# A change to a kernel

A Trainium2 kernel in raw Bass. Each change is traced through the code before it is run; then its result is given, and at the end why.

## The inputs

From the reference program:

~~~python
kernel_name = 'mk_seq_postln_d1_jaxref_r4_62a1d0'
~~~

The reference program's inputs, by name, type and shape:

~~~text
L0_attn_x: float32 [8, 512, 512]
L0_attn_in_proj_w: float32 [1536, 512]
L0_attn_in_proj_b: float32 [1536]
L0_attn_short_w: float32 [1536, 1, 3]
L0_attn_short_b: float32 [1536]
L0_attn_mlp_w0: float32 [64, 3]
L0_attn_mlp_b0: float32 [64]
L0_attn_sin_freq: float32 [1, 64]
L0_attn_mlp_w1: float32 [64, 64]
L0_attn_mlp_b1: float32 [64]
L0_attn_mlp_w2: float32 [64, 64]
L0_attn_mlp_b2: float32 [64]
L0_attn_mlp_w3: float32 [512, 64]
L0_attn_filter_bias: float32 [512]
L0_attn_out_proj_w: float32 [512, 512]
L0_attn_out_proj_b: float32 [512]
L0_ffn_wq_gate: int32 [1408, 512]
L0_ffn_s_gate: float32 [1408]
L0_ffn_wq_up: int32 [1408, 512]
L0_ffn_s_up: float32 [1408]
L0_ffn_wq_down: int32 [512, 1408]
L0_ffn_s_down: float32 [512]
~~~

## The kernel

This version passes the check below. Parts that the changes do not touch are left out, as marked.

~~~python
from contextlib import ExitStack
import concourse.bass as bass
from concourse import mybir
P = 128
NSEQ, L, D = 8, 512, 512
HID = 1408
TB = L // P
CB = D // P
HB = HID // P
TAPS = 3
ORDER = 64
HALVES = 2 * NSEQ
W = 2 * P
EPS = 1e-5
ZERO_POINT = 128.0
V, X1, X0 = 0, 1, 2
COLS = {V: 2, X1: 1, X0: 0}
MAGIC = 12582912.0
TWO_PI = 6.283185307179586
TWO_PI_HI = 6.28125
PI_BELOW = 3.1415925
LN1, LN2 = 0, 1
# ... lines 23 to 27 left out
ALU = mybir.AluOpType
ACT = mybir.ActivationFunctionType
NFLOAT, NCODE = 18, 35
SLOTS = 6
def unit(n, beat):
    m, q = (n - 4, HB - 2 + beat) if beat < 2 else (n - 3, beat - 2)
    return (m, q) if 0 <= m < HALVES else None
def before(m, q):
    return (m, q - 1) if q else (m - 1, HB - 1)
PAIRS_OF_BEAT = [[(0, 0)], [(0, 1), (0, 2)], [(0, 3)], [(1, 1)], [(1, 2)], [(1, 3)], [(2, 2)], [(2, 3)], [(3, 3)], [], []]
PROJECTION_OF_BEAT = {1: (0, V), 2: (0, X1), 3: (1, V), 4: (1, X1), 5: (0, X0), 6: (1, X0)}
INVERSE_OF_BEAT = {2: 0, 5: 1, 8: 2}
SPECTRUM_OF_BEAT = {0: (0, 1), 3: (2,), 6: (3,)}
def shared(n, beat):
    ips, out, steps = n < HALVES, 0 <= n - 2 < HALVES, []
    if beat == 0 and 0 <= n - 3 < HALVES:
        steps += [("x2t", n - 3, 0), ("x2t", n - 3, 1)]
    if beat in (6, 7) and out:
        steps += [("op", n - 2, beat - 6)]
    if beat in PROJECTION_OF_BEAT and ips:
        steps += [("ip", n, *PROJECTION_OF_BEAT[beat])]
    if beat in (7, 8) and ips:
# ... lines 50 to 52 left out
    if beat in INVERSE_OF_BEAT and 1 <= n <= HALVES:
        steps += [("iv", n - 1, INVERSE_OF_BEAT[beat])]
    if beat in (9, 10) and n > 0 and n % 2 == 1 and n + 1 < HALVES:
        steps += [("xt", (n + 1) // 2, 2 * (beat - 9) + b) for b in range(2)]
    return steps
READER = {"ip": "conv", "iv": "z", "op": "ln1", "tv": "vsplit", "xt": "xsplit", "x2t": "x2split"}
def readers(products):
    steps = []
    for kind, *at in products:
        steps += [(READER[kind], *at)]
        if kind == "ip" and at[2] == X1:
            steps += [("v1", at[0], at[1])]
    return steps
def beat_steps(n, beat):
    convs, out, ffn = 1 <= n <= HALVES, 0 <= n - 2 < HALVES, 0 <= n - 3 < HALVES
    done = 0 <= n - 4 < HALVES
    u = unit(n, beat)
    steps = []
# ... lines 71 to 74 left out
    if beat in SPECTRUM_OF_BEAT and convs:
# ... lines 76 to 104 left out
        steps += [("norm", LN2, n - 4)]
    if beat == 7 and done:
        steps += [("store", n - 4, 0), ("store", n - 4, 1)]
    if beat == 3 and out:
        steps += [("resid", n - 2, 0), ("resid", n - 2, 1)]
    if beat in (7, 8) and out:
        steps += [("stat", LN1, n - 2, beat - 7)]
    if beat == 8 and out:
# ... lines 113 to 115 left out
    if beat in (9, 10):
        steps += readers([p for p in shared(n, beat) if p[0] == "xt"])
    for i, ready in enumerate((1, 4, 7, 9)):
        if beat == ready and convs:
            steps += [("psplit", n - 1, i)]
    if beat == 9 and n % 2 == 1 and n + 1 < HALVES:
        steps += [("xload", (n + 1) // 2, tb) for tb in (2, 3)]
    if beat == 10 and n % 2 == 1 and n + 3 < HALVES:
        steps += [("xload", (n + 3) // 2, tb) for tb in (0, 1)]
    return steps
def setup_steps(n, beat):
    steps = []
    if n == 0:
        steps += [("stage", k) for k in {1: (2, 3), 2: (4, 5), 3: (6, 7), 4: (8,), 5: (9, 10), 6: (11, 12), 7: (13, 14),
                                         8: (15, 16), 9: (17,)}.get(beat, ())]
        steps += {1: [("net", 1)], 2: [("net", 2)], 3: [("kmm", d) for d in range(TB)],
                  5: [("spec", 0, 0), ("spec", 0, 1)], 6: [("spec", 1, 0), ("spec", 1, 1)],
                  7: [("spec", 2, 0), ("spec", 2, 1)], 9: [("spec", 3, 0), ("spec", 3, 1)]}.get(beat, [])
    if n in (1, 2):
        k = 2 * (11 * (n - 1) + beat - 2)
        steps += [("code", c) for c in (k, k + 1) if 0 <= c < NCODE]
    return steps
def program():
    steps = [("xt", 0, 0), ("xt", 0, 1), ("xsplit", 0, 0), ("xsplit", 0, 1), ("stage", 0), ("xt", 0, 2), ("xt", 0, 3),
             ("xsplit", 0, 2), ("xsplit", 0, 3), ("stage", 1), ("net", 0)]
    for n in range(HALVES + 4):
        for beat in range(HB):
            steps += beat_steps(n, beat) + setup_steps(n, beat)
    return steps
def count(steps, *kinds):
    return {s: k for k, s in enumerate(s for s in steps if s[0] in kinds)}
def build(nc, x, win, wout, wg, wu, wd, fwd, shifted, inv, decay, z_pos, w0, w1, w2, w3, net_cols, fbias,
          conv_w, conv_cols, gate_cols, up_cols, down_row, out_row, identity, out):
    ctx = ExitStack()
    with ctx:
        def sb(name, shape, dt):
            return ctx.enter_context(nc.sbuf_tensor(name, shape, dt))
        def sem(name):
            return ctx.enter_context(nc.semaphore(name))
        steps = program()
        use = count(steps, "xt", "ip", "tv", "iv", "op", "x2t")
        convs = count(steps, "conv")
        made = count(steps, "mul", "ln2")
        temp = {s: k for k, s in enumerate(s for s in steps if s[0] == "ln2" or s[0] == "mul" and (s[2] or s[4]))}
        win_hi, win_lo = (sb(f"win_{n}", [P, CB, 3 * D], F32R) for n in ("hi", "lo"))
        wout_hi, wout_lo = (sb(f"wout_{n}", [P, CB, D], F32R) for n in ("hi", "lo"))
        wg_sb, wu_sb = (sb(f"w{n}_sb", [P, CB, HID], BF16) for n in "gu")
        wd_sb = sb("wd_sb", [P, 3, D], F32R)
        fwd_hi, fwd_lo = (sb(f"fwd_{n}", [P, 2 * P], F32R) for n in ("hi", "lo"))
        inv_hi, inv_lo = (sb(f"inv_{n}", [P, 2, P], F32R) for n in ("hi", "lo"))
        filt = sb("filt", [P, TB, 2, D], F32)
        ident = sb("ident", [P, P], F32)
        down_scale = sb("down_scale", [P, D], F32)
        out_bias = sb("out_bias", [P, D], F32)
        taps = sb("taps", [P, 12, TAPS], F32)
        in_out_bias = sb("in_out_bias", [P, 2, 12], F32)
        conv_bias = sb("conv_bias", [P, TAPS, 12], F32)
        gate_scale, up_scale = (sb(f"{n}_scale", [P, HB], F32) for n in ("gate", "up"))
        net = sb("net", [ORDER, 4], F32)
        small_w = sb("small_w", [ORDER, 3, ORDER], F32)
        minus_half = sb("minus_half", [P, 2], F32)
        xstage = sb("xstage", [P, 2, D], F32)
        xT_hi, xT_lo = (sb(f"xT_{n}", [P, CB, L], F32R) for n in ("hi", "lo"))
        cv = sb("cv", [P, 2, L], F32)
        cx1 = sb("cx1", [P, L], F32)
        cx0 = sb("cx0", [P, CB, L], F32)
        vT_hi, vT_lo = (sb(f"vT_{n}", [P, TB, W], F32R) for n in ("hi", "lo"))
        acc = sb("acc", [P, TB, 2, W], F32)
        acc_hi, acc_lo = (sb(f"acc_{n}", [P, 2, 2, W], F32R) for n in ("hi", "lo"))
        tmp = sb("tmp", [P, 4, 2, W], F32)
        za_hi, za_lo = (sb(f"za_{n}", [P, 2, L], F32R) for n in ("hi", "lo"))
        zb_hi, zb_lo = (sb(f"zb_{n}", [P, 2, 2, P], F32R) for n in ("hi", "lo"))
        x2 = sb("x2", [P, SLOTS, D], F32)
        x2T_hi, x2T_lo = (sb(f"x2T_{n}", [P, CB, L], F16) for n in ("hi", "lo"))
        hid = sb("hid", [P, 2, W], F32)
        hid_hi, hid_lo = (sb(f"hid_{n}", [P, 2, W], F32R) for n in ("hi", "lo"))
        stats = sb("stats", [P, 2, 2, 6], F32)
        moments = sb("moments", [P, 2, 2, 2], F32)
        var_eps, rstd, shift = (sb(n, [P, 2, 2], F32) for n in ("var_eps", "rstd", "shift"))
        gate_up = [ctx.enter_context(nc.psum_tensor(f"gate_up{n}", [P, 2, W], F32)) for n in range(2)]
        down = [ctx.enter_context(nc.psum_tensor(f"down{n}", [P, D], F32)) for n in range(2)]
        spectrum = [ctx.enter_context(nc.psum_tensor(f"spectrum{n}", [P, 2, W], F32)) for n in range(2)]
        bank = [ctx.enter_context(nc.psum_tensor(f"bank{n}", [P, D], F32)) for n in range(2)]
        wd_scratch = nc.dram_tensor("wd_scratch", (HID, D), F32).ap()
# ... lines 200 to 204 left out
        x_in = [sem(f"x_in{n}") for n in range(TB)]
        res_in = [sem(f"res_in{n}") for n in range(SLOTS)]
        stored = [sem(f"stored{n}") for n in range(SLOTS)]
        stage_hi, stage_used, code_done = sem("stage_hi"), sem("stage_used"), sem("code_done")
        bias_step, half_set = sem("bias_step"), sem("half_set")
        net_mm, net_step, net_sin = sem("net_mm"), sem("net_step"), sem("net_sin")
        k_mm, k_done, filt_mm, filt_done = sem("k_mm"), sem("k_done"), sem("filt_mm"), sem("filt_done")
        bank_ready, spectrum_ready = sem("bank_ready"), sem("spectrum_ready")
        gate_up_ready, down_done = sem("gate_up_ready"), sem("down_done")
        bank_read, made_done = sem("bank_read"), sem("made_done")
        temp_added = sem("temp_added")
        x_hi_done = sem("x_hi_done")
        tap2_done, tap1_done, v1_done = sem("tap2_done"), sem("tap1_done"), sem("v1_done")
        v_hi_done, acc_hi_done, acc_lo_done = sem("v_hi_done"), sem("acc_hi_done"), sem("acc_lo_done")
        z_hi_done, z_lo_done = sem("z_hi_done"), sem("z_lo_done")
        res_biased, x2_hi_done = sem("res_biased"), sem("x2_hi_done")
        silu_done, h_done, h_hi_done, h_lo_done = sem("silu_done"), sem("h_done"), sem("h_hi_done"), sem("h_lo_done")
        ln_stat, ln_mean, ln_var, ln_rstd, ln_shift, ln_done = (
            [sem(f"ln{w}_{n}") for w in (1, 2)] for n in ("stat", "mean", "var", "rstd", "shift", "done"))
        def f32(ap):
            return ap.bitcast(F32)
        def flat(ap):
            return ap.rearrange("p a b -> p (a b)")
        def rows(kb):
            return slice(kb * P, (kb + 1) * P)
        floats = []
# ... lines 231 to 235 left out
                    floats.append((src, win_hi[:, kb:kb + 2, cs], win_lo[:, kb:kb + 2, cs]))
            if h == 0:
                floats.append((fwd, fwd_hi[:, :], fwd_lo[:, :]))
        floats.append((inv, flat(inv_hi[:, :, :]), flat(inv_lo[:, :, :])))
        for kb in range(CB):
            floats.append((wout[rows(kb), :], wout_hi[:, kb, :], wout_lo[:, kb, :]))
        def float_slot(k):
            src, hi, _ = floats[k]
            if len(src.shape) == 3:
                return x2[:, k % 4, :].rearrange("p (a c) -> p a c", a=2)
            return x2[:, k % 4, :src.shape[-1]]
        codes, down_code = [], {}
        for a in range(0, HID, D):
# ... lines 249 to 256 left out
        saves_before = [[sum(codes[c][2] is None for c in range(n, k, 4)) for k in range(NCODE + 1)] for n in range(4)]
        assert len(floats) == NFLOAT and len(codes) == NCODE
        gate_codes = {0: down_code[0], 4: down_code[4], 8: down_code[8]}
        fwd_shifted = x2T_hi[:, :, :].bitcast(F32)
        filter_k = acc[:, :, :, :].rearrange("p d r c -> p d (r c)")
        arg = flat(tmp[:ORDER, 0, :, :]).rearrange("p (a b) -> p a b", a=4)
        turns = flat(tmp[:ORDER, 1, :, :]).rearrange("p (a b) -> p a b", a=4)
        def temp_of(step):
            return tmp[:, temp[step] % 4, :, :]
        def z_of(n, i):
            if n % 2 == 0:
                return za_hi[:, :, rows(i)], za_lo[:, :, rows(i)]
            return zb_hi[:, i % 2, :, :], zb_lo[:, i % 2, :, :]
        def x_tile(s, tb):
            return x2[:, 2 + tb, :] if s == 0 and tb >= 2 else xstage[:, tb % 2, :]
        def slot_of(m, b):
            return (2 * m + b) % SLOTS, (2 * m + b) // SLOTS
        def pair_block(m, b):
            return 2 * (m % 2) + b
        block = ctx.enter_context(nc.Block())
        @block.sync
        def _(sp):
            def load_x(s, tb):
                if s and tb >= 2:
                    sp.wait_ge(bank_ready, use["xt", s, tb - 2] + 1)
                elif s > 1:
                    sp.wait_ge(bank_ready, use["xt", s - 1, tb + 2] + 1)
                elif s:
                    sp.wait_ge(bank_ready, use["xt", 0, tb] + 1)
                row = (s * TB + tb) * P
                sp.dma_start(x_tile(s, tb), x[row:row + P, :]).then_inc(x_in[tb], 16)
            def load_float(k):
                if k >= 4:
                    sp.wait_ge(stage_used, k - 3)
                sp.dma_start(float_slot(k), floats[k][0]).then_inc(staged[k % 4], 16)
            def load_code(k):
                src, cols, _ = codes[k]
                n = k % 4
                if n >= 2 and k < 4:
                    sp.wait_ge(bank_ready, use["xt", 0, n] + 1)
                elif k >= 4 and codes[k - 4][2] is None:
                    sp.wait_ge(wd_saved[n], 16 * saves_before[n][k])
                elif k >= 4:
                    sp.wait_ge(code_done, k - 3)
                sp.dma_start(code_slots[n][:, :cols].bitcast(I32), src).then_inc(code_in[n], 16)
            def load_down(index):
                j, n = index % HB, index % 3
                if index < HB:
                    sp.wait_ge(wd_saved[down_code[j] % 4], 16 * saves_before[down_code[j] % 4][down_code[j] + 1])
                if index >= 3:
                    sp.wait_ge(down_done, index - 2)
                sp.dma_start(f32(wd_sb[:, n, :]), wd_scratch[rows(j), :]).then_inc(wd_in[n], 16)
# ... lines 309 to 314 left out
            sp.dma_start(small_w[:, 1, :], w1).then_inc(consts_in, 16)
            sp.dma_start(small_w[:, 2, :], w2).then_inc(consts_in, 16)
            for k in range(2, 7):
                load_float(k)
            sp.dma_start(fwd_shifted[:, 0, :], fwd).then_inc(decay_in, 16)
            sp.dma_start(fwd_shifted[:, 1, :], shifted).then_inc(decay_in, 16)
            for k in range(7, NFLOAT):
                load_float(k)
            for tb in range(2):
                load_x(1, tb)
            sp.wait_ge(k_mm, TB)
            sp.dma_start(down_scale[:, :], down_row).then_inc(late_in, 16)
            sp.dma_start(out_bias[:, :], out_row).then_inc(late_in, 16)
            for k in range(4):
                load_code(k)
            for kind, *at in steps:
# ... lines 331 to 340 left out
                elif kind == "store":
                    m, b = at
                    slot, _ = slot_of(m, b)
                    sp.wait_ge(ln_done[LN2], 2 * m + b + 1)
                    row = (2 * m + b) * P
                    sp.dma_start(out[row:row + P, :], x2[:, slot, :]).then_inc(stored[slot], 16)
                elif kind == "resid":
                    m, b = at
                    slot, past = slot_of(m, b)
                    if past:
                        sp.wait_ge(stored[slot], 16 * past)
                    elif m == 2:
                        sp.wait_ge(code_done, NCODE)
                        sp.wait_ge(wd_saved[2], 16 * saves_before[2][NCODE])
                        sp.wait_ge(wd_saved[3], 16 * saves_before[3][NCODE])
                    row = (2 * m + b) * P
# ... lines 357 to 360 left out
        def _(act):
            A = nc.scalar.activation
# ... lines 363 to 374 left out
            for kind, *at in steps:
# ... lines 376 to 397 left out
                elif kind == "xsplit":
                    s, tb = at
                    k = use["xt", s, tb]
                    act.wait_ge(bank_ready, k + 1)
                    src = bank[k % 2][:, :].rearrange("p (c t) -> p c t", c=CB)
                    A(xT_hi[:, :, rows(tb)], src, ACT.Copy).then_inc(x_hi_done, 1)
                elif kind == "conv":
                    n, c, t = at
                    q = COLS[t] * CB + 2 * (n % 2) + c
                    k = use["ip", n, c, t]
                    act.wait_ge(bank_ready, k + 1)
                    if t == V and n > 0:
                        act.wait_ge(bank_ready, use["tv", n - 1, 1] + 1)
                    elif t == X1:
                        act.wait_ge(v1_done, 2 * n + c)
                    elif t == X0 and n >= 2:
                        act.wait_ge(z_lo_done, TB * (n - 1))
                    dst = (cv[:, c, :], cx1[:, :], cx0[:, 2 * (n % 2) + c, :])[t]
                    for a, b in ((0, 1), (1, 2), (2, L)):
                        last = A(dst[:, a:b], bank[k % 2][:, a:b], ACT.Identity, scale=taps[:, q, 2:3],
                                 bias=conv_bias[:, min(a, 2), q:q + 1])
                    last.then_inc(tap2_done, 1)
                elif kind == "vsplit":
                    n, jp = at
                    k = use["tv", n, jp]
                    act.wait_ge(bank_ready, k + 1)
                    if n > 0:
                        act.wait_ge(spectrum_ready, TB * (n - 1) + 2 * jp + 2)
                    A(flat(vT_hi[:, 2 * jp:2 * jp + 2, :]), bank[k % 2][:, :], ACT.Copy).then_inc(v_hi_done, 1)
                elif kind == "psplit":
                    n, i = at
                    act.wait_ge(temp_added, temp["mul", n, i, i, 1] + 1)
                    if 4 * n + i >= 2:
                        act.wait_ge(bank_ready, use["iv", n - (i < 2), (i + 2) % 4] + 1)
                    A(acc_hi[:, i % 2, :, :], acc[:, i, :, :], ACT.Copy).then_inc(acc_hi_done, 1)
                elif kind == "z":
                    n, i = at
                    act.wait_ge(bank_read, use["iv", n, i] + 1)
                    s, h = n // 2, n % 2
                    if h == 0 and s > 0:
                        act.wait_ge(bank_ready, use["op", 2 * (s - 1) + i // 2, i % 2] + 1)
                    elif h == 1 and i >= 2:
                        act.wait_ge(bank_ready, use["op", 2 * s, i - 2] + 1)
                    elif h == 1 and s > 0:
                        act.wait_ge(bank_ready, use["op", 2 * s - 1, i] + 1)
                    A(z_of(n, i)[0], cx0[:, 2 * h:2 * h + 2, rows(i)], ACT.Copy).then_inc(z_hi_done, 1)
                elif kind == "norm":
# ... lines 445 to 473 left out
        def _(pool):
            G = nc.gpsimd
            G.memset(minus_half[:, :], -0.5).then_inc(half_set, 1)
            for kind, *at in steps:
                if kind == "v1":
                    n, c = at
                    pool.wait_ge(bank_read, use["ip", n, c, X1] + 1)
                    G.tensor_tensor(cv[:, c, :], cv[:, c, :], cx1[:, :], ALU.mult).then_inc(v1_done, 1)
                elif kind == "acc":
                    n, j, i, part = at
                    first, second = ("mul", n, j, i, 0), ("mul", n, j, i, 1)
                    if part == 0 and j:
                        pool.wait_ge(made_done, made[first] + 1)
                        pool.wait_ge(temp_added, temp["mul", n, j - 1, i, 1] + 1)
                        G.tensor_tensor(acc[:, i, :, :], acc[:, i, :, :], temp_of(first), ALU.add).then_inc(temp_added, 1)
                    elif part:
                        pool.wait_ge(made_done, made[second] + 1)
                        if j:
                            pool.wait_ge(temp_added, temp[first] + 1)
                        t = temp_of(second)
                        G.tensor_tensor(acc[:, i, 0, :], acc[:, i, 0, :], t[:, 1, :], ALU.subtract)
                        G.tensor_tensor(acc[:, i, 1, :], acc[:, i, 1, :], t[:, 0, :], ALU.add).then_inc(temp_added, 1)
                elif kind == "psplit":
                    n, i = at
                    pool.wait_ge(acc_hi_done, TB * n + i + 1)
                    G.tensor_tensor(acc_lo[:, i % 2, :, :], acc[:, i, :, :], f32(acc_hi[:, i % 2, :, :]), ALU.subtract)\
                     .then_inc(acc_lo_done, 1)
                elif kind == "z":
                    n, i = at
                    h = n % 2
                    hi, lo = z_of(n, i)
                    pool.wait_ge(z_hi_done, TB * n + i + 1)
                    G.tensor_tensor(lo, cx0[:, 2 * h:2 * h + 2, rows(i)], f32(hi), ALU.subtract).then_inc(z_lo_done, 1)
                elif kind == "resid":
                    m, b = at
                    slot, past = slot_of(m, b)
                    pool.wait_ge(res_in[slot], 16 * (past + 1))
                    if m == 0:
                        pool.wait_ge(late_in, 32)
                    G.tensor_tensor(x2[:, slot, :], x2[:, slot, :], out_bias[:, :], ALU.add).then_inc(res_biased, 1)
                elif kind == "x2add":
                    m, b = at
                    slot, _ = slot_of(m, b)
                    pool.wait_ge(made_done, made["ln2", m, b] + 1)
                    G.tensor_tensor(x2[:, slot, :], x2[:, slot, :], flat(temp_of(("ln2", m, b))), ALU.add).then_inc(temp_added, 1)
                elif kind == "var":
                    w, m = at
                    pool.wait_ge(ln_var[w], m + 1)
                    pool.wait_ge(ln_done[w], 2 * m)
                    G.tensor_tensor(rstd[:, w, :], var_eps[:, w, :], minus_half[:, :], ALU.pow).then_inc(ln_rstd[w], 1)
        @block.vector
        def _(dve):
            Vv = nc.vector
            TT, STT, TS = Vv.tensor_tensor, Vv.scalar_tensor_tensor, Vv.tensor_scalar
            dve.wait_ge(taps_in, 80)
            done = 0
            for row, tap, base in ((0, 2, in_out_bias[:, 1, :]), (1, 1, conv_bias[:, 0, :]), (2, 0, conv_bias[:, 1, :])):
                TT(conv_bias[:, row, :], in_out_bias[:, 0, :], taps[:, :, tap], ALU.mult).then_inc(bias_step, 1)
                dve.wait_ge(bias_step, done + 1)
                TT(conv_bias[:, row, :], conv_bias[:, row, :], base, ALU.add).then_inc(bias_step, 1)
                dve.wait_ge(bias_step, done + 2)
                done += 2
            for kind, *at in steps:
                if kind == "stage":
                    k, = at
                    dve.wait_ge(stage_hi, k + 1)
                    _, hi, lo = floats[k]
                    TT(lo, float_slot(k), f32(hi), ALU.subtract).then_inc(stage_used, 1)
                elif kind == "net":
                    layer, = at
# ... lines 544 to 568 left out
                elif kind == "xsplit":
                    s, tb = at
                    k = use["xt", s, tb]
                    dve.wait_ge(x_hi_done, TB * s + tb + 1)
                    src = bank[k % 2][:, :].rearrange("p (c t) -> p c t", c=CB)
                    TT(xT_lo[:, :, rows(tb)], src, f32(xT_hi[:, :, rows(tb)]), ALU.subtract).then_inc(bank_read, 1)
                elif kind == "conv":
                    n, c, t = at
                    q = COLS[t] * CB + 2 * (n % 2) + c
                    k = use["ip", n, c, t]
                    number = convs["conv", n, c, t]
                    src = bank[k % 2]
                    dst = (cv[:, c, :], cx1[:, :], cx0[:, 2 * (n % 2) + c, :])[t]
                    dve.wait_ge(tap2_done, number + 1)
                    STT(out=dst[:, 1:], in0=src[:, :L - 1], scalar=taps[:, q, 1:2], in1=dst[:, 1:],
                        op0=ALU.mult, op1=ALU.add).then_inc(tap1_done, 1)
                    dve.wait_ge(tap1_done, number + 1)
                    STT(out=dst[:, 2:], in0=src[:, :L - 2], scalar=taps[:, q, 0:1], in1=dst[:, 2:],
                        op0=ALU.mult, op1=ALU.add).then_inc(bank_read, 1)
                elif kind == "vsplit":
                    n, jp = at
                    k = use["tv", n, jp]
                    dve.wait_ge(v_hi_done, 2 * n + jp + 1)
                    TT(flat(vT_lo[:, 2 * jp:2 * jp + 2, :]), bank[k % 2][:, :], f32(flat(vT_hi[:, 2 * jp:2 * jp + 2, :])),
                       ALU.subtract).then_inc(bank_read, 1)
                elif kind == "mul":
                    n, j, i, part = at
# ... lines 596 to 608 left out
                    k_part = filt[:, i - j, part:part + 1, h * W:(h + 1) * W].to_broadcast([P, 2, W])
                    TT(dst, spectrum[j % 2][:, :, :], k_part, ALU.mult).then_inc(made_done, 1)
                elif kind == "z":
                    n, i = at
                    h = n % 2
                    k = use["iv", n, i]
                    dve.wait_ge(bank_ready, k + 1)
                    dve.wait_ge(bank_read, use["ip", n, 1, X0] + 1)
                    y = cx0[:, 2 * h:2 * h + 2, rows(i)]
                    TT(y, bank[k % 2][:, :W].rearrange("p (c t) -> p c t", c=2), y, ALU.mult).then_inc(bank_read, 1)
                elif kind == "ln1":
                    m, b = at
                    k = use["op", m, b]
                    slot, _ = slot_of(m, b)
                    dve.wait_ge(bank_ready, k + 1)
                    dve.wait_ge(res_biased, 2 * m + b + 1)
                    TT(x2[:, slot, :], bank[k % 2][:, :], x2[:, slot, :], ALU.add).then_inc(bank_read, 1)
                elif kind == "ln2":
                    m, b = at
# ... lines 628 to 631 left out
                    dve.wait_ge(temp_added, temp[step] - 3)
                    TT(flat(temp_of(step)), down[b][:, :], down_scale[:, :], ALU.mult).then_inc(made_done, 1)
                elif kind == "stat":
                    w, m, b = at
                    if w == LN1:
                        dve.wait_ge(bank_read, use["op", m, b] + 1)
                    else:
                        dve.wait_ge(temp_added, temp["ln2", m, b] + 1)
                    Vv.bn_stats(stats[:, w, b, :], x2[:, slot_of(m, b)[0], :]).then_inc(ln_stat[w], 1)
                elif kind == "var":
                    w, m = at
# ... lines 643 to 675 left out
        def _(pe):
            mm = nc.tensor.matmul
            def three(out_ap, terms):
                last, n = None, len(terms)
                for k, (ah, al, bh, bl) in enumerate(terms):
                    mm(out_ap, ah, bh, start=k == 0, stop=False)
                    mm(out_ap, ah, bl, start=False, stop=False)
                    last = mm(out_ap, al, bh, start=False, stop=k == n - 1)
                return last
            def free_bank(k):
                if k >= 2:
                    pe.wait_ge(bank_read, k - 1)
                return bank[k % 2]
            pe.wait_ge(taps_in, 80)
            for kind, *at in steps:
                if kind == "net":
                    layer, = at
                    pe.wait_ge(net_sin, layer) if layer else pe.wait_ge(consts_in, 96)
                    rhs = down_scale[:3, :] if layer == 0 else flat(arg)
                    lhsT = small_w[:3, 0, :] if layer == 0 else small_w[:, layer, :]
# ... lines 696 to 715 left out
                elif kind == "ip":
# ... lines 717 to 719 left out
                    if n < 2:
                        pe.wait_ge(stage_used, (0, 7)[n] + 2 * t + 2)
                    if n % 2 == 0 and (c, t) == (0, V):
                        pe.wait_ge(bank_read, use["xt", n // 2, TB - 1] + 1)
                    at0 = COLS[t] * D + (2 * (n % 2) + c) * P
                    cs = slice(at0, at0 + P)
                    three(dst[:, :], [(win_hi[:, kb, cs], win_lo[:, kb, cs], xT_hi[:, kb, :], xT_lo[:, kb, :])
                                      for kb in range(CB)]).then_inc(bank_ready, 1)
                elif kind == "xt":
                    s, tb = at
                    k = use["xt", s, tb]
                    dst = free_bank(k)
                    pe.wait_ge(x_in[tb], 16 * (s + 1))
                    for c in range(CB):
                        last = nc.tensor.transpose(dst[:, rows(c)], x_tile(s, tb)[:, rows(c)], ident[:, :])
                    last.then_inc(bank_ready, 1)
                elif kind == "tv":
                    n, jp = at
                    k = use["tv", n, jp]
                    dst = free_bank(k)
                    pe.wait_ge(v1_done, 2 * n + 2)
                    for j in range(2):
                        for c in range(2):
                            last = nc.tensor.transpose(dst[:, (2 * j + c) * P:(2 * j + c + 1) * P], cv[:, c, rows(2 * jp + j)],
                                                       ident[:, :])
                    last.then_inc(bank_ready, 1)
                elif kind == "fw":
                    n, j = at
                    k = TB * n + j
                    pe.wait_ge(bank_read, use["tv", n, j // 2] + 1)
                    if k >= 2:
                        pe.wait_ge(made_done, made["mul", n - (j < 2), (j + 2) % 4, 3, 1] + 1)
                    elif k == 0:
                        pe.wait_ge(filt_done, 2 * TB)
                        pe.wait_ge(stage_used, 7)
                    for r in range(2):
                        last = three(spectrum[k % 2][:, r, :], [(fwd_hi[:, rows(r)], fwd_lo[:, rows(r)], vT_hi[:, j, :],
                                                                 vT_lo[:, j, :])])
                    last.then_inc(spectrum_ready, 1)
                elif kind == "iv":
                    n, i = at
                    k = use["iv", n, i]
                    dst = free_bank(k)
                    pe.wait_ge(acc_lo_done, TB * n + i + 1)
                    if k == use["iv", 0, 0]:
                        pe.wait_ge(stage_used, 14)
                    for c in range(2):
                        cs = rows(c)
                        last = three(dst[:, cs], [(acc_hi[:, i % 2, r, cs], acc_lo[:, i % 2, r, cs], inv_hi[:, r, :],
                                                   inv_lo[:, r, :]) for r in range(2)])
                    last.then_inc(bank_ready, 1)
                elif kind == "op":
                    m, b = at
                    k = use["op", m, b]
                    dst = free_bank(k)
                    tb, s = pair_block(m, b), m // 2
                    pe.wait_ge(z_lo_done, TB * (2 * s + 1) + tb + 1)
                    if m == 0:
                        pe.wait_ge(stage_used, NFLOAT)
# ... lines 779 to 783 left out
                elif kind == "x2t":
# ... lines 785 to 788 left out
                    for c in range(CB):
                        last = nc.tensor.transpose(dst[:, rows(c)], x2[:, slot_of(m, b)[0], rows(c)], ident[:, :])
                    last.then_inc(bank_ready, 1)
                elif kind == "gu":
                    m, q = at
                    k = HB * m + q
                    if q == 0:
                        pe.wait_ge(bank_read, use["x2t", m, 1] + 1)
                    if m == 0 and q in gate_codes:
                        pe.wait_ge(code_done, gate_codes[q])
                    if k >= 2:
                        pe.wait_ge(h_done, k - 1)
                    ts = slice((m % 2) * W, (m % 2 + 1) * W)
                    for part, w in enumerate((wg_sb, wu_sb)):
# ... lines 803 to 827 left out
    inv = np.concatenate([cos.T / P, -sin.T / P], axis=1)
# ... lines 829 to 838 left out
    def columns(v, n):
        return v.reshape(n, P).T
# ... lines 841 to 853 left out
ORDER_OF_ARGUMENTS = ["x", "win", "wout", "wg", "wu", "wd", "fwd", "shifted", "inv", "decay", "z_pos", "w0", "w1", "w2",
                      "w3", "net_cols", "fbias", "conv_w", "conv_cols", "gate_cols", "up_cols", "down_row", "out_row",
                      "identity"]
def kernel(**inputs):
    import concourse.bacc as _bacc
    from concourse import mybir as _mybir
    from concourse.bass_utils import run_bass_kernel_spmd as _run
    arrays = {**shape_constants(), **layouts(inputs)}
    nc = _bacc.Bacc("TRN2", target_bir_lowering=False, num_devices=1, dynamic_dma_scratch_size=1024)
    args = [nc.dram_tensor(f"in_{n}", arrays[n].shape, _mybir.dt.from_np(arrays[n].dtype), kind="ExternalInput").ap()
            for n in ORDER_OF_ARGUMENTS]
    out = nc.dram_tensor("out", (NSEQ * L, D), _mybir.dt.float32, kind="ExternalOutput").ap()
    build(nc, *args, out)
    r = _run(nc, [{f"in_{n}": arrays[n] for n in ORDER_OF_ARGUMENTS}], core_ids=[0])
    return r.results[0]["out"].reshape(NSEQ, L, D)
~~~

## The check

Each version is built for the chip and then run in the instruction-level simulator with its race detector on. The run must end, and the outputs must be finite and agree with the reference within bounds. A version can fail by a data race, a semaphore race, a deadlock, NaN or inf, wrong values, a read of memory that it has not written, or a refusal by the build. The simulator fills memory that was never written with NaN and refuses most reads of bytes that still belong to an earlier tile.

## Change 1, to the kernel above

~~~diff
--- before.py
+++ after.py
@@ -59,6 +59,7 @@
 def readers(products):
     steps = []
     for kind, *at in products:
+        steps += [("ylow", *at)] if kind == "iv" else []
         steps += [(READER[kind], *at)]
         if kind == "ip" and at[2] == X1:
             steps += [("v1", at[0], at[1])]
@@ -105,8 +106,10 @@
         steps += [("norm", LN2, n - 4)]
     if beat == 7 and done:
         steps += [("store", n - 4, 0), ("store", n - 4, 1)]
-    if beat == 3 and out:
-        steps += [("resid", n - 2, 0), ("resid", n - 2, 1)]
+    if beat == 9 and 0 <= n - 1 < HALVES:
+        steps += [("residload", n - 1, 0), ("residload", n - 1, 1)]
+    if beat == 10 and 0 <= n - 1 < HALVES:
+        steps += [("resid", n - 1, 0), ("resid", n - 1, 1)]
     if beat in (7, 8) and out:
         steps += [("stat", LN1, n - 2, beat - 7)]
     if beat == 8 and out:
@@ -118,10 +121,8 @@
     for i, ready in enumerate((1, 4, 7, 9)):
         if beat == ready and convs:
             steps += [("psplit", n - 1, i)]
-    if beat == 9 and n % 2 == 1 and n + 1 < HALVES:
-        steps += [("xload", (n + 1) // 2, tb) for tb in (2, 3)]
-    if beat == 10 and n % 2 == 1 and n + 3 < HALVES:
-        steps += [("xload", (n + 3) // 2, tb) for tb in (0, 1)]
+    if beat in (6, 8) and n % 2 == 1 and n + 1 < HALVES:
+        steps += [("xload", (n + 1) // 2, tb) for tb in ((1, ) if beat == 6 else (0, 2, 3))]
     return steps
 def setup_steps(n, beat):
     steps = []
@@ -162,20 +163,18 @@
         wg_sb, wu_sb = (sb(f"w{n}_sb", [P, CB, HID], BF16) for n in "gu")
         wd_sb = sb("wd_sb", [P, 3, D], F32R)
         fwd_hi, fwd_lo = (sb(f"fwd_{n}", [P, 2 * P], F32R) for n in ("hi", "lo"))
-        inv_hi, inv_lo = (sb(f"inv_{n}", [P, 2, P], F32R) for n in ("hi", "lo"))
+        inv_parts = sb("inv_parts", [P, 2, 2, P], F32R)
         filt = sb("filt", [P, TB, 2, D], F32)
         ident = sb("ident", [P, P], F32)
         down_scale = sb("down_scale", [P, D], F32)
         out_bias = sb("out_bias", [P, D], F32)
         taps = sb("taps", [P, 12, TAPS], F32)
         in_out_bias = sb("in_out_bias", [P, 2, 12], F32)
-        conv_bias = sb("conv_bias", [P, TAPS, 12], F32)
         gate_scale, up_scale = (sb(f"{n}_scale", [P, HB], F32) for n in ("gate", "up"))
         net = sb("net", [ORDER, 4], F32)
-        small_w = sb("small_w", [ORDER, 3, ORDER], F32)
         minus_half = sb("minus_half", [P, 2], F32)
-        xstage = sb("xstage", [P, 2, D], F32)
         xT_hi, xT_lo = (sb(f"xT_{n}", [P, CB, L], F32R) for n in ("hi", "lo"))
+        u = sb("u", [P, 2, TAPS - 1 + L], F32)
         cv = sb("cv", [P, 2, L], F32)
         cx1 = sb("cx1", [P, L], F32)
         cx0 = sb("cx0", [P, CB, L], F32)
@@ -188,6 +187,7 @@
         x2 = sb("x2", [P, SLOTS, D], F32)
         x2T_hi, x2T_lo = (sb(f"x2T_{n}", [P, CB, L], F16) for n in ("hi", "lo"))
         hid = sb("hid", [P, 2, W], F32)
+        y_low = sb("y_low", [P, 2, P], F32)
         hid_hi, hid_lo = (sb(f"hid_{n}", [P, 2, W], F32R) for n in ("hi", "lo"))
         stats = sb("stats", [P, 2, 2, 6], F32)
         moments = sb("moments", [P, 2, 2, 2], F32)
@@ -206,7 +206,7 @@
         res_in = [sem(f"res_in{n}") for n in range(SLOTS)]
         stored = [sem(f"stored{n}") for n in range(SLOTS)]
         stage_hi, stage_used, code_done = sem("stage_hi"), sem("stage_used"), sem("code_done")
-        bias_step, half_set = sem("bias_step"), sem("half_set")
+        pads_set, half_set = sem("pads_set"), sem("half_set")
         net_mm, net_step, net_sin = sem("net_mm"), sem("net_step"), sem("net_sin")
         k_mm, k_done, filt_mm, filt_done = sem("k_mm"), sem("k_done"), sem("filt_mm"), sem("filt_done")
         bank_ready, spectrum_ready = sem("bank_ready"), sem("spectrum_ready")
@@ -214,9 +214,9 @@
         bank_read, made_done = sem("bank_read"), sem("made_done")
         temp_added = sem("temp_added")
         x_hi_done = sem("x_hi_done")
-        tap2_done, tap1_done, v1_done = sem("tap2_done"), sem("tap1_done"), sem("v1_done")
+        tap2_done, tap1_done, conv_done, v1_done = sem("tap2_done"), sem("tap1_done"), sem("conv_done"), sem("v1_done")
         v_hi_done, acc_hi_done, acc_lo_done = sem("v_hi_done"), sem("acc_hi_done"), sem("acc_lo_done")
-        z_hi_done, z_lo_done = sem("z_hi_done"), sem("z_lo_done")
+        y_low_done, y_done, z_hi_done, z_lo_done = sem("y_low_done"), sem("y_done"), sem("z_hi_done"), sem("z_lo_done")
         res_biased, x2_hi_done = sem("res_biased"), sem("x2_hi_done")
         silu_done, h_done, h_hi_done, h_lo_done = sem("silu_done"), sem("h_done"), sem("h_hi_done"), sem("h_lo_done")
         ln_stat, ln_mean, ln_var, ln_rstd, ln_shift, ln_done = (
@@ -236,13 +236,13 @@
                     floats.append((src, win_hi[:, kb:kb + 2, cs], win_lo[:, kb:kb + 2, cs]))
             if h == 0:
                 floats.append((fwd, fwd_hi[:, :], fwd_lo[:, :]))
-        floats.append((inv, flat(inv_hi[:, :, :]), flat(inv_lo[:, :, :])))
+        floats.append((inv.rearrange("p (r t) -> p r t", r=2), inv_parts[:, :, 0, :], inv_parts[:, :, 1, :]))
         for kb in range(CB):
             floats.append((wout[rows(kb), :], wout_hi[:, kb, :], wout_lo[:, kb, :]))
         def float_slot(k):
             src, hi, _ = floats[k]
             if len(src.shape) == 3:
-                return x2[:, k % 4, :].rearrange("p (a c) -> p a c", a=2)
+                return x2[:, k % 4, :2 * src.shape[-1]].rearrange("p (a c) -> p a c", a=2)
             return x2[:, k % 4, :src.shape[-1]]
         codes, down_code = [], {}
         for a in range(0, HID, D):
@@ -257,6 +257,7 @@
         saves_before = [[sum(codes[c][2] is None for c in range(n, k, 4)) for k in range(NCODE + 1)] for n in range(4)]
         assert len(floats) == NFLOAT and len(codes) == NCODE
         gate_codes = {0: down_code[0], 4: down_code[4], 8: down_code[8]}
+        small_w = flat(hid[:ORDER, :, :])[:, :3 * ORDER].rearrange("p (a b) -> p a b", a=3)
         fwd_shifted = x2T_hi[:, :, :].bitcast(F32)
         filter_k = acc[:, :, :, :].rearrange("p d r c -> p d (r c)")
         arg = flat(tmp[:ORDER, 0, :, :]).rearrange("p (a b) -> p a b", a=4)
@@ -267,8 +268,8 @@
             if n % 2 == 0:
                 return za_hi[:, :, rows(i)], za_lo[:, :, rows(i)]
             return zb_hi[:, i % 2, :, :], zb_lo[:, i % 2, :, :]
-        def x_tile(s, tb):
-            return x2[:, 2 + tb, :] if s == 0 and tb >= 2 else xstage[:, tb % 2, :]
+        def x_tile(tb):
+            return (u[:, 0, TAPS - 1:], cx1[:, :], cv[:, 0, :], cv[:, 1, :])[tb]
         def slot_of(m, b):
             return (2 * m + b) % SLOTS, (2 * m + b) // SLOTS
         def pair_block(m, b):
@@ -277,14 +278,15 @@
         @block.sync
         def _(sp):
             def load_x(s, tb):
-                if s and tb >= 2:
-                    sp.wait_ge(bank_ready, use["xt", s, tb - 2] + 1)
-                elif s > 1:
-                    sp.wait_ge(bank_ready, use["xt", s - 1, tb + 2] + 1)
+                n = 2 * s - 1
+                if s and tb == 0:
+                    sp.wait_ge(conv_done, convs["conv", n, 1, X0] + 1)
+                elif s and tb == 1:
+                    sp.wait_ge(v1_done, 2 * n + 2)
                 elif s:
-                    sp.wait_ge(bank_ready, use["xt", 0, tb] + 1)
+                    sp.wait_ge(bank_ready, use["tv", n, 1] + 1)
                 row = (s * TB + tb) * P
-                sp.dma_start(x_tile(s, tb), x[row:row + P, :]).then_inc(x_in[tb], 16)
+                sp.dma_start(x_tile(tb), x[row:row + P, :]).then_inc(x_in[tb], 16)
             def load_float(k):
                 if k >= 4:
                     sp.wait_ge(stage_used, k - 3)
@@ -292,9 +294,7 @@
             def load_code(k):
                 src, cols, _ = codes[k]
                 n = k % 4
-                if n >= 2 and k < 4:
-                    sp.wait_ge(bank_ready, use["xt", 0, n] + 1)
-                elif k >= 4 and codes[k - 4][2] is None:
+                if k >= 4 and codes[k - 4][2] is None:
                     sp.wait_ge(wd_saved[n], 16 * saves_before[n][k])
                 elif k >= 4:
                     sp.wait_ge(code_done, k - 3)
@@ -320,8 +320,6 @@
             sp.dma_start(fwd_shifted[:, 1, :], shifted).then_inc(decay_in, 16)
             for k in range(7, NFLOAT):
                 load_float(k)
-            for tb in range(2):
-                load_x(1, tb)
             sp.wait_ge(k_mm, TB)
             sp.dma_start(down_scale[:, :], down_row).then_inc(late_in, 16)
             sp.dma_start(out_bias[:, :], out_row).then_inc(late_in, 16)
@@ -344,7 +342,7 @@
                     sp.wait_ge(ln_done[LN2], 2 * m + b + 1)
                     row = (2 * m + b) * P
                     sp.dma_start(out[row:row + P, :], x2[:, slot, :]).then_inc(stored[slot], 16)
-                elif kind == "resid":
+                elif kind == "residload":
                     m, b = at
                     slot, past = slot_of(m, b)
                     if past:
@@ -405,18 +403,25 @@
                     n, c, t = at
                     q = COLS[t] * CB + 2 * (n % 2) + c
                     k = use["ip", n, c, t]
+                    number = convs["conv", n, c, t]
                     act.wait_ge(bank_ready, k + 1)
+                    if number == 0:
+                        act.wait_ge(pads_set, 1)
+                    if number < 2 or number % 12 < 2:
+                        act.wait_ge(bank_ready, use["xt", n // 2, TB - 1] + 1)
+                    if number >= 2:
+                        act.wait_ge(conv_done, number - 1)
+                    half = u[:, number % 2, TAPS - 1:]
+                    A(half, bank[k % 2][:, :], ACT.Identity, bias=in_out_bias[:, 0, q:q + 1]).then_inc(bank_read, 1)
                     if t == V and n > 0:
                         act.wait_ge(bank_ready, use["tv", n - 1, 1] + 1)
                     elif t == X1:
                         act.wait_ge(v1_done, 2 * n + c)
                     elif t == X0 and n >= 2:
                         act.wait_ge(z_lo_done, TB * (n - 1))
+                    act.wait_ge(bank_read, k + 1)
                     dst = (cv[:, c, :], cx1[:, :], cx0[:, 2 * (n % 2) + c, :])[t]
-                    for a, b in ((0, 1), (1, 2), (2, L)):
-                        last = A(dst[:, a:b], bank[k % 2][:, a:b], ACT.Identity, scale=taps[:, q, 2:3],
-                                 bias=conv_bias[:, min(a, 2), q:q + 1])
-                    last.then_inc(tap2_done, 1)
+                    A(dst, half, ACT.Identity, scale=taps[:, q, 2:3], bias=in_out_bias[:, 1, q:q + 1]).then_inc(tap2_done, 1)
                 elif kind == "vsplit":
                     n, jp = at
                     k = use["tv", n, jp]
@@ -430,9 +435,17 @@
                     if 4 * n + i >= 2:
                         act.wait_ge(bank_ready, use["iv", n - (i < 2), (i + 2) % 4] + 1)
                     A(acc_hi[:, i % 2, :, :], acc[:, i, :, :], ACT.Copy).then_inc(acc_hi_done, 1)
+                elif kind == "ylow":
+                    n, i = at
+                    k = use["iv", n, i]
+                    act.wait_ge(bank_ready, k + 1)
+                    if TB * n + i:
+                        act.wait_ge(y_done, TB * n + i)
+                    sums = bank[k % 2][:, :].rearrange("p (c l t) -> p c l t", c=2, l=2)
+                    A(y_low[:, :, :], sums[:, :, 1, :], ACT.Copy).then_inc(y_low_done, 1)
                 elif kind == "z":
                     n, i = at
-                    act.wait_ge(bank_read, use["iv", n, i] + 1)
+                    act.wait_ge(y_done, TB * n + i + 1)
                     s, h = n // 2, n % 2
                     if h == 0 and s > 0:
                         act.wait_ge(bank_ready, use["op", 2 * (s - 1) + i // 2, i % 2] + 1)
@@ -477,7 +490,7 @@
             for kind, *at in steps:
                 if kind == "v1":
                     n, c = at
-                    pool.wait_ge(bank_read, use["ip", n, c, X1] + 1)
+                    pool.wait_ge(conv_done, convs["conv", n, c, X1] + 1)
                     G.tensor_tensor(cv[:, c, :], cv[:, c, :], cx1[:, :], ALU.mult).then_inc(v1_done, 1)
                 elif kind == "acc":
                     n, j, i, part = at
@@ -525,14 +538,8 @@
         def _(dve):
             Vv = nc.vector
             TT, STT, TS = Vv.tensor_tensor, Vv.scalar_tensor_tensor, Vv.tensor_scalar
+            Vv.memset(u[:, :, :TAPS - 1], 0.0).then_inc(pads_set, 1)
             dve.wait_ge(taps_in, 80)
-            done = 0
-            for row, tap, base in ((0, 2, in_out_bias[:, 1, :]), (1, 1, conv_bias[:, 0, :]), (2, 0, conv_bias[:, 1, :])):
-                TT(conv_bias[:, row, :], in_out_bias[:, 0, :], taps[:, :, tap], ALU.mult).then_inc(bias_step, 1)
-                dve.wait_ge(bias_step, done + 1)
-                TT(conv_bias[:, row, :], conv_bias[:, row, :], base, ALU.add).then_inc(bias_step, 1)
-                dve.wait_ge(bias_step, done + 2)
-                done += 2
             for kind, *at in steps:
                 if kind == "stage":
                     k, = at
@@ -575,16 +582,15 @@
                 elif kind == "conv":
                     n, c, t = at
                     q = COLS[t] * CB + 2 * (n % 2) + c
-                    k = use["ip", n, c, t]
                     number = convs["conv", n, c, t]
-                    src = bank[k % 2]
                     dst = (cv[:, c, :], cx1[:, :], cx0[:, 2 * (n % 2) + c, :])[t]
+                    half = u[:, number % 2, :]
                     dve.wait_ge(tap2_done, number + 1)
-                    STT(out=dst[:, 1:], in0=src[:, :L - 1], scalar=taps[:, q, 1:2], in1=dst[:, 1:],
+                    STT(out=dst, in0=half[:, 1:1 + L], scalar=taps[:, q, 1:2], in1=dst,
                         op0=ALU.mult, op1=ALU.add).then_inc(tap1_done, 1)
                     dve.wait_ge(tap1_done, number + 1)
-                    STT(out=dst[:, 2:], in0=src[:, :L - 2], scalar=taps[:, q, 0:1], in1=dst[:, 2:],
-                        op0=ALU.mult, op1=ALU.add).then_inc(bank_read, 1)
+                    STT(out=dst, in0=half[:, :L], scalar=taps[:, q, 0:1], in1=dst,
+                        op0=ALU.mult, op1=ALU.add).then_inc(conv_done, 1)
                 elif kind == "vsplit":
                     n, jp = at
                     k = use["tv", n, jp]
@@ -612,10 +618,13 @@
                     n, i = at
                     h = n % 2
                     k = use["iv", n, i]
-                    dve.wait_ge(bank_ready, k + 1)
-                    dve.wait_ge(bank_read, use["ip", n, 1, X0] + 1)
+                    dve.wait_ge(conv_done, convs["conv", n, 1, X0] + 1)
                     y = cx0[:, 2 * h:2 * h + 2, rows(i)]
-                    TT(y, bank[k % 2][:, :W].rearrange("p (c t) -> p c t", c=2), y, ALU.mult).then_inc(bank_read, 1)
+                    sums = bank[k % 2][:, :].rearrange("p (c l t) -> p c l t", c=2, l=2)
+                    dve.wait_ge(y_low_done, TB * n + i + 1)
+                    TT(y_low[:, :, :], sums[:, :, 0, :], y_low[:, :, :], ALU.add).then_inc(bank_read, 1)
+                    dve.wait_ge(bank_read, k + 1)
+                    TT(y, y_low[:, :, :], y, ALU.mult).then_inc(y_done, 1)
                 elif kind == "ln1":
                     m, b = at
                     k = use["op", m, b]
@@ -731,7 +740,7 @@
                     dst = free_bank(k)
                     pe.wait_ge(x_in[tb], 16 * (s + 1))
                     for c in range(CB):
-                        last = nc.tensor.transpose(dst[:, rows(c)], x_tile(s, tb)[:, rows(c)], ident[:, :])
+                        last = nc.tensor.transpose(dst[:, rows(c)], x_tile(tb)[:, rows(c)], ident[:, :])
                     last.then_inc(bank_ready, 1)
                 elif kind == "tv":
                     n, jp = at
@@ -764,9 +773,10 @@
                     if k == use["iv", 0, 0]:
                         pe.wait_ge(stage_used, 14)
                     for c in range(2):
-                        cs = rows(c)
-                        last = three(dst[:, cs], [(acc_hi[:, i % 2, r, cs], acc_lo[:, i % 2, r, cs], inv_hi[:, r, :],
-                                                   inv_lo[:, r, :]) for r in range(2)])
+                        both, high = dst[:, c * W:(c + 1) * W], dst[:, c * W:c * W + P]
+                        for r in range(2):
+                            mm(both, acc_hi[:, i % 2, r, rows(c)], flat(inv_parts[:, r, :, :]), start=r == 0, stop=False)
+                            last = mm(high, acc_lo[:, i % 2, r, rows(c)], inv_parts[:, r, 0, :], start=False, stop=r == 1)
                     last.then_inc(bank_ready, 1)
                 elif kind == "op":
                     m, b = at
~~~

### Trace

1. Hunks in order.
- `readers`: a `ylow` step goes before each `z`.
- `beat_steps`: `residload` at beat 9, `resid` at beat 10, both for half n-1; `xload` moves to beats 6 and 8.
- SBUF: `inv_parts`, `u` and `y_low` come; `conv_bias`, `small_w` and `xstage` go, with `small_w` now a view of `hid`.
- Semaphores: `pads_set`, `conv_done`, `y_low_done`, `y_done` come; `bias_step` goes.
- `floats`, `float_slot`: the inverse matrix is staged as [P, 2, P].
- `x_tile`: tiles live in `u`, `cx1`, `cv`; `load_x` and `load_code` get new waits.
- ACT `conv` copies the bank to `u` and increments `bank_read`; ACT `ylow` is new; `z` waits on `y_done`.
- Pool `v1` waits on `conv_done`.
- DVE: pad memset; conv reads `u`; `z` adds `y_low`.
- PE: `xt` source and the `iv` matmuls.

2. Space. Per partition, `u` adds 2*514*4 = 4112 bytes and `y_low` 1024. Removed are `xstage` 4096, `small_w` 768 and `conv_bias` 144. The net is +128 bytes, and `inv_parts` equals the old pair at 2048. The growth is small.

3. Does `u` supply every tap? The pads are columns 0 and 1, set once by `Vv.memset(u[:, :, :TAPS - 1], 0.0)`. ACT writes columns 2..513. Tap 1 reads `half[:, 1:1 + L]`, tap 0 reads `half[:, :L]`, and tap 2 uses `half` on ACT. Conv 0 waits for `pads_set`, and x tile 0 loads from column 2 on. The ACT write and its second ACT read are separated by `act.wait_ge(bank_read, k + 1)`. Reuse of a half waits for `conv_done >= number - 1`, which is conv number-2. Bytes are covered.

4. Do x tiles collide with conv buffers? For s=1, tile 0 waits for conv (1,1,X0), number 11, so half 0 (last conv 10) is free. Tile 1 in `cx1` waits for `v1_done >= 4`, the last pool read of `cx1` in half 1. Tiles 2 and 3 wait for `tv (1,1)`, the last read of `cv`. Convs 12 and 13 wait for the last `xt` of s=1 before writing `u`, and later ACT writes to `cv` and `cx1` follow on the same queue. `xt` itself waits for `x_in`. Closed.

5. Inverse product. For each c, `both` writes 256 columns and `high` the first 128. r=0 uses start, and the rest accumulate. c=1's start clears bits of the bank, but c=0 is already complete, so nothing more accumulates there. The sums are hi*hi + lo*hi in columns 0..127 and hi*lo in columns 128..255. ACT copies the second part, then DVE adds one PSUM operand and one SBUF operand; `y_low_done` keeps the two engines apart in the bank. `y_done` guards reuse of `y_low`. Values are right.

6. Residual loads. At n=1, beat 9, slots 0 and 1 are written. They were float staging, last subtracted by DVE stages 16 and 17 at n=0; SP has by then waited for `conv_done >= 12`, later on DVE. For m=3 the stored wait covers m=0, whose store sits at n=4 beat 7, before `residload` at n=4 beat 9. No fault shows in the printed lines.

7. Who increments `bank_read` now? Before, conv incremented it from DVE with `.then_inc(bank_read, 1)`, as did `xsplit`, `vsplit`, `z` and `ln1`; one DVE queue gave the printed increments one order. Now ip reads are counted by ACT, and the others by DVE. The counter is used as a position in the product list: `pe.wait_ge(bank_read, k - 1)`. So is the increment for product k always ordered after that of k-1?

8. Cases that are ordered. ip after ip: both on ACT. A DVE reader after an ip: DVE's conv waits for `tap2_done`, which follows ACT's wait for `bank_read >= k + 1`. ip after iv: ACT's `z` waits for `y_done`, which DVE posts after its bank read. First ip of halves 0 and 2, directly after xt: PE waits for `use["xt", n // 2, TB - 1] + 1`.

9. ip after op. At n=2 beat 6, `shared` lists `("op", 0, 0)` then `("ip", 2, 1, X0)`; call them products k-1 and k. The op reader is `ln1`, DVE only; its read also waits for `res_biased`. ACT's conv first waits for `bank_ready >= k + 1`. PE posted that after `free_bank(k)`, which needs only `bank_read >= k - 1`, that is, products through k-2 read. Then comes `conv_done >= number - 1`, an earlier conv, which on DVE precedes this `ln1` if readers follow product order. ACT then reads the bank and increments. Nothing printed makes it wait for `ln1 (0,0)`. The wait `act.wait_ge(bank_read, k + 1)` stands after the increment, so it orders only what follows.

10. Consequence by numbers. `bank_read` stands at k-1. ACT's increment may bring it to k before `ln1` has read bank (k-1)%2. Product k+1 is `op (0,1)` at beat 7, with `pe.wait_ge(bank_read, k)`. This wait can be met by ACT's increment for k or by DVE's for k-1. If by ACT's, PE overwrites the bank that DVE still has to read; the Trainium skill's PSUM page says same-bank accesses by two engines are neither arbitrated nor stalled. The `stat` wait `bank_read >= use["op", m, b] + 1` reads the shared counter too, though DVE's own queue sits behind it.

11. Could another edge restore order? `beat_steps` and `shared` are partly left out, so where ACT's other steps fall is not fully visible. `psplit` at beat 7 waits for pool work fed by DVE, but it is appended late in that beat, and its product need not follow `ln1`. At n=2 the feed-forward of half 0 has not begun. A similar pair is `tv (0,1)` then `ip (1,0,V)`: DVE's `vsplit` subtraction increments after ACT's high copy, and conv 6 waits only for `conv_done >= 5` and `bank_ready`. There `psplit (0,0)` at n=1 beat 1 might intervene, depending on unseen lines. x2t followed by ip at beat 1 is alike, with its reader unseen.

12. Ranking. The operands, bytes and tile loads close. The open fault is the shared counter fed by two unordered queues, met at the first tv/ip or op/ip neighbour. The data race on the bank is its consequence and depends on which increment arrives first, while the ambiguous wait exists on every schedule. The forecast is a semaphore race on `bank_read`.

Verdict before the run: it fails with a semaphore race (chance of passing: 10 in 100).

### Result

The version failed with a semaphore race.

~~~text
SemaphoreRace: Activation (I-1037) increments semaphore 151:bank_read from 36 to 37 and is not ordered after PE (I-8584)'s wait for it >= 36, which can be met by DVE (I-5172) (incremented it to 36) and also by this update: on hardware the wait may pass after either.
~~~

## Trying a fix

Steps 9 and 10 found this. The message's DVE increment to 36 is likely that of `ln1 (0,0)`, Activation's 36 to 37 that of `ip (2,1,X0)`, and PE's wait that of `op (0,1)`. Activation must await earlier bank reads before incrementing `bank_read`; this covers every `ip` neighbour.

~~~diff
--- before.py
+++ after.py
@@ -412,4 +412,5 @@
                     if number >= 2:
                         act.wait_ge(conv_done, number - 1)
+                    act.wait_ge(bank_read, k)
                     half = u[:, number % 2, TAPS - 1:]
                     A(half, bank[k % 2][:, :], ACT.Identity, bias=in_out_bias[:, 0, q:q + 1]).then_inc(bank_read, 1)
~~~

Activation's increment for product k now follows all k earlier ones, and DVE's next increment follows it through `tap2_done`, so `bank_read` has one order. The `stat` and `z` waits are unambiguous too. The awaited reader stands earlier in the step list, so a deadlock is unlikely unless a left-out line breaks that order. The other risk is a second fault hidden so far, in the early residual loads or in the reused buffers. Chance of passing: 82 in 100.

The patched version passed the check.

The run confirms that the added wait removes the race; it was not run on a chip. The patch cures the fault: with one shared counter, Activation's increment has to follow the earlier ones. It gives up the overlap of Activation's read of one bank with DVE's read of the other. The match to `ln1 (0,0)`, `ip (2,1,X0)` and `op (0,1)` rested partly on left-out lines, and the run does not prove it. The `z` wait on `bank_read` was not ambiguous before the patch if the readers follow product order: Activation's own `z` waits for `y_done`, which DVE posts after that wait, so Activation's next increment already came later.

## Why change 1 failed

An increment that a wait does not count is safe when it is ordered after the wait, or after the increments that the wait counted. The rule is settled from the tools' source, and the message applies it. Before the change the printed readers all incremented `bank_read` from DVE's queue, so the count was also a position.

A chip could be harmed (not run): PE could write a bank that DVE has still to read.

The trace in hindsight. Steps 7, 9 and 10 decided it. Step 1 is loose that `load_code` gets new waits: the diff only removes its wait for `xt`, which does not bear on the verdict.

Step 10's "though DVE's own queue sits behind it" is by queue order alone no protection for `stat`: the Trainium skill's VectorE page says that a read after a write on the same engine needs more than queue order. In the patched version that wait is unambiguous, since a later increment from Activation follows the ones it counts.

Step 11's `tv`/`ip` and `x2t`/`ip` neighbours rested on left-out lines, so step 12's "first tv/ip or op/ip neighbour" is settled only as far as the likely op/ip pair. The added wait covers all of them.

To carry over. When one kind of reader moves to another engine but keeps incrementing a shared counter used as a position, check for each wait on it that every increment the wait does not count is ordered after the wait, or after the increments that the wait counts.
